# A change to a kernel

A Trainium2 kernel in Tile. Each change is traced through the code before it is run; then its result is given, and at the end why.

## The inputs

From the reference program:

~~~python
kernel_name = 'mk_flamingo_gated_d4_seqx_r8_c29ca9'
~~~

The reference program's inputs, by name, type and shape:

~~~text
x: float32 [16, 56, 256]
ctx_512: float32 [16, 1500, 64]
g_xattn: float32 [4]
g_ffn: float32 [4]
L0_xattn_Wq: float32 [256, 256]
L0_xattn_Wkv_expand: float32 [512, 64]
L0_xattn_Wout: float32 [256, 256]
L0_ffn_Wg: float32 [16, 256]
L0_ffn_W1: float32 [16, 176, 256]
L0_ffn_W2: float32 [16, 256, 176]
L0_ffn_W3: float32 [16, 176, 256]
L0_ffn_W1s: float32 [352, 256]
L0_ffn_W2s: float32 [256, 352]
L0_ffn_W3s: float32 [352, 256]
L1_xattn_Wq: float32 [2048, 256]
L1_xattn_w_kc_q: float32 [16, 128, 192]
L1_xattn_w_kc_kv: float32 [16, 128, 64]
L1_xattn_W_qr: float32 [16, 192, 64]
L1_xattn_W_kr: float32 [16, 64, 64]
L1_xattn_Wo: float32 [256, 2048]
L1_ffn_weight: float8_e4m3fn [256, 256]
L1_ffn_weight_scale: float32 []
L1_ffn_input_scale: bfloat16 []
L2_xattn_Wq: float32 [2048, 256]
L2_xattn_w_kc_q: float32 [16, 128, 192]
L2_xattn_w_kc_kv: float32 [16, 128, 64]
L2_xattn_W_qr: float32 [16, 192, 64]
L2_xattn_W_kr: float32 [16, 64, 64]
L2_xattn_Wo: float32 [256, 2048]
L2_ffn_router_w: float32 [256, 8]
L2_ffn_gate_w: float32 [8, 256, 512]
L2_ffn_up_w: float32 [8, 256, 512]
L2_ffn_down_w: float32 [8, 512, 256]
L3_xattn_Wq: float32 [2048, 256]
L3_xattn_w_kc_q: float32 [16, 128, 192]
L3_xattn_w_kc_kv: float32 [16, 128, 64]
L3_xattn_W_qr: float32 [16, 192, 64]
L3_xattn_W_kr: float32 [16, 64, 64]
L3_xattn_Wo: float32 [256, 2048]
L3_ffn_router_w: float32 [16, 256]
L3_ffn_expert_bias: float32 [16]
L3_ffn_gate_proj: float32 [16, 256, 224]
L3_ffn_up_proj: float32 [16, 256, 224]
L3_ffn_down_proj: float32 [16, 224, 256]
~~~

## The kernel

This version passes the check below. Parts that the changes do not touch are left out, as marked.

~~~python
from contextlib import ExitStack, contextmanager
import numpy as np
import concourse.bass as bass
import concourse.tile as tile
from concourse import mybir
from concourse._compat import with_exitstack
from concourse.masks import make_identity
F32 = mybir.dt.float32
BF16 = mybir.dt.bfloat16
I32 = mybir.dt.int32
U8 = mybir.dt.uint8
AF = mybir.ActivationFunctionType
# ... lines 13 to 15 left out
B, S, D = 16, 56, 256
L, DC = 1500, 64
H = 16
TP = 2 * S
# ... lines 20 to 22 left out
QT = 128
EPS = 1e-5
MOE = {0: (16, 88, 2, 4, 2, 22, 1), 2: (8, 128, 4, 1, 1, 6, 0), 3: (16, 112, 2, 4, 2, 22, 5)}
# ... lines 26 to 28 left out
C_U, C_BASE, C_J, C_D4, C_D1, C_ROW, C_C, C_E, C_CAND, C_P, C_M, C_N = 0, 112, 128, 132, 164, 172, 215, 217, 218, 219, 221, 223
# ... lines 30 to 33 left out
def bcast(ap, axis, n):
    ap = ap.unsqueeze(axis)
    shape = list(ap.shape)
    shape[axis] = n
    return ap.to_broadcast(shape)
@with_exitstack
def flamingo_kernel(ctx: ExitStack, tc: tile.TileContext, d: dict, out: bass.AP):
# ... lines 41 to 43 left out
    const = ctx.enter_context(tc.tile_pool(name="const", bufs=1))
    wpool = ctx.enter_context(tc.tile_pool(name="wpool", bufs=2))
    stat = ctx.enter_context(tc.tile_pool(name="stat", bufs=2))
    psm = ctx.enter_context(tc.tile_pool(name="psm", bufs=2, space=PSUM))
    in_order = tc.keep_in_program_order
# ... lines 49 to 51 left out
    def room(n):
        return misc()[:, 0:n] if lent[0] is None else lent[0][:, QT : QT + n]
# ... lines 54 to 57 left out
    def load_constants():
        in_order(nc.gpsimd.dma_start(small, d["small"]))
# ... lines 60 to 65 left out
    kv = const.tile([KP, NT, KC, 2, DC], F32, name="kv")
    small = const.tile([128, C_N], F32, name="small")
    xnT = const.tile([128, 2, NT, TP], F32, name="xnT")
    ones = const.tile([128, 128], F32, name="ones")
    nc.vector.memset(ones, 1.0)
    onesb = const.tile([128, 512], BF16, name="onesb")
    nc.vector.memset(onesb, 1.0)
    def occupy(n):
        ps = misc()
        for _ in range(n):
            in_order(nc.tensor.matmul(ps, onesb[:, 0:128], onesb, start=True, stop=True))
# ... lines 77 to 79 left out
    turned_kv = dram.tile([NT, 128, L], F32, name="turned_kv")
    def inverse_root(pool, var, n=1):
        v = pool.tile([TP, 2, n], F32, name="v")
        half = pool.tile([TP, n], I32, name="halfbits")
        y = pool.tile([TP, n], F32, name="y")
        in_order(nc.vector.tensor_scalar(v[:, 0], var, EPS, None, ALU.add))
        in_order(nc.vector.tensor_scalar(half, v[:, 0].bitcast(I32), 1, None, ALU.logical_shift_right))
        in_order(nc.vector.tensor_scalar(y.bitcast(I32), half, -1.0, float(0x5F3759DF), ALU.mult, ALU.add))
# ... lines 88 to 101 left out
    def rest_of(root):
        while True:
            try:
                next(root)
            except StopIteration as e:
                return e.value
    class Normed:
# ... lines 109 to 129 left out
        def turn(self, t, o=None):
# ... lines 131 to 134 left out
            in_order(nc.scalar.copy(xnT[:, :, t : t + 2, :] if o is None else o, ps))
    class Next:
        def __init__(self, l):
# ... lines 138 to 142 left out
            self.made = {}
        def absorb(self, *gs):
            todo = [absorbing(self.l, g, self.G, self.pool, self.made, in_order) for g in gs]
            while todo:
                todo = [a for a in todo if next(a, self) is not self]
        def tile(self, t):
            n = self.normed
            n.stats(t)
            if t % 2 == 0 and t > 0:
                n.apply(t - 2)
                n.turn(t - 2)
            if t % 2 == 1:
                n.root(t - 1)
# ... lines 156 to 162 stand in the diff
        room = {"wkc": 512, "wqr": 256}.get(name, size)
        w = wpool.tile([128, room], F32, tag=name, name=name)[0:p, 0:size]
        w = w.rearrange("p (n a) -> p n a", n=n) if len(rest) == 1 else w.rearrange("p (n a c) -> p n a c", n=n, a=rest[0])
# ... lines 166 to 181 stand in the diff
                ps = misc()[:, 0 : 2 * DQ].rearrange("p (j c) -> p j c", j=2)
                for j in range(2):
                    pin(nc.tensor.matmul(ps[:, j, :], wq[:, j, k * 128 : (k + 1) * 128], wkc[:, j, :], start=True, stop=True))
                pin(nc.scalar.copy(M[:, k, 0:256].rearrange("p (j c) -> p j c", j=2), ps[:, :, 0:128]))
                rest = M[:, k, 256:384].rearrange("p (b j c) -> p j b c", b=2, j=2)
                pin(nc.scalar.copy(rest, ps[:, :, 128:DQ].rearrange("p j (b c) -> p j b c", b=2)))
                yield
            ps = misc()
            for i in range(2):
                pin(nc.tensor.matmul(ps[:, i * 128 : (i + 1) * 128], wqr[:, 0, i, :], wkr[:, 0, :], start=True, stop=True))
            e = pool.tile([128, 2, 128], F32, name="er", bufs=bufs)
            pin(nc.scalar.copy(e.rearrange("p i c -> p (i c)"), ps[:, 0:256]))
            yield
            made[g] = M, e
        else:
            ps = misc()
            for i in range(2):
                for j in range(2):
# ... lines 200 to 211 stand in the diff
            mps = ps[:, 0:256].rearrange("p (k j c) -> p k j c", k=2, j=2)
            for k in range(2):
                for j in range(2):
                    pin(nc.tensor.matmul(mps[:, k, j, :], wq[:, j, k * 128 : (k + 1) * 128], f[:, j, :], start=True, stop=True))
            M = pool.tile([128, 2, 128], F32, name="M", bufs=bufs)
            pin(nc.scalar.copy(M.rearrange("p k c -> p (k c)"), ps[:, 0:256]))
            yield
            made[g] = M
        ps = misc()
# ... lines 221 to 224 left out
    def spread(qT, ps, g, half, scalar=False, pin=lambda i: i):
# ... lines 226 to 237 left out
    def queries(l, qT, G, pp, made):
        with ExitStack() as st:
            p1 = st.enter_context(tc.tile_pool(name=f"q{l}c", bufs=1, reuse_waits="tile"))
# ... lines 241 to 255 left out
            def project_roped(g, half, M):
                rs = []
                for c in range(3):
# ... lines 259 to 262 left out
                    r = pp.tile([128, 8, S], F32, name="r", bufs=5)
                    o = pp.tile([128, 8, S], F32, name="ro", bufs=3)
# ... lines 265 to 271 left out
            def project_turned(g, half, rs, e):
                ps = ps_q.tile([128, 4 * TP], F32, name="q_ps")
                nc.tensor.matmul(ps, e[:, 1, :], rs[2], start=True, stop=False, skip_group_check=True)
                for j in range(2):
                    nc.tensor.matmul(
                        ps[64 * j : 64 * j + 64, :], e[:, 0, j * DC : (j + 1) * DC], rs[j], start=False, stop=True, skip_group_check=True
                    )
                spread(qT, ps, g, half, scalar=True)
            n = len(made)
            before = None
            for g, half in [(g, half) for half in range(2) for g in range(n)] + [(g, half) for g in range(n, H // 2) for half in range(2)]:
                if g + 1 >= n and half == (0 if g >= n else 1) and g + 1 < H // 2:
                    for _ in absorbing(l, g + 1, G, pp, made, lambda i: i):
                        pass
                M = made[g]
                if l != 2 and (g, half) == (H // 2 - 1, 1):
                    continue
                if l == 2:
                    rs = project_roped(g, half, M[0])
                    if before:
                        project_turned(*before)
                    before = g, half, rs, M[1]
                else:
                    project(g, half, M)
            if before:
                project_turned(*before)
        def late():
# ... lines 299 to 302 left out
            for k in range(2):
                in_order(nc.tensor.matmul(ps, made[H // 2 - 1][:, k, :], xT[:, k, 4 * TP :], start=k == 0, stop=k == 1))
# ... lines 305 to 307 left out
    def attention_mha(router, roping, sh):
        with ExitStack() as st:
# ... lines 310 to 316 left out
            def load(name, shape, src, queue):
                w = ap1.tile(shape, F32, name=name)
                in_order(queue.dma_start(w, src))
                return w
            k0 = ap1.tile([TP, NT, DC], F32, name="k0")
# ... lines 322 to 326 left out
            wk = load("wk", [DC, 4, 128], d["L0_wk"], nc.scalar)
            load_x(2, nc.sync)
            wv = load("wv", [DC, D], d["L0_wv"], nc.scalar)
# ... lines 330 to 337 left out
            k0d = ap1.tile([DC, B, 2, S], F32, name="k0d")
# ... lines 339 to 346 left out
            for i in range(2):
                for b in range(2):
                    in_order(nc.gpsimd.tensor_copy(vbs[i][:, b, :, 32:34], bcast(small[0:TP, C_M : C_M + 2], 1, H // 2)))
# ... lines 350 to 352 left out
            for _ in range(6):
                next(clear)
            for half in range(2):
                ps = turns()
                for i in range(4):
                    in_order(nc.tensor.transpose(ps[0:DC, i * TP : (i + 1) * TP], k0[:, 4 * half + i, :], ident[0:TP, 0:TP]))
                o = k0d[:, 8 * half : 8 * half + 8]
                i = bcast(ps[0:DC, 0 : 4 * TP].rearrange("p (n s) -> p n s", s=S), 2, 2)
                in_order(nc.scalar.copy(o, i))
            made = {}
            def keys(t):
# ... lines 364 to 366 left out
                made["k", t] = ps
            def keep_keys(t):
                ps = made.pop(("k", t))
# ... lines 370 to 372 left out
            def make_values(t):
# ... lines 374 to 378 left out
                made["v", t] = ps
            def keep_values(t):
                pv = made.pop(("v", t)).rearrange("p (b g a c) -> p b g a c", b=2, g=H // 2, a=2)
                for a in range(2):
                    in_order(nc.scalar.activation(vbs[t % 2][:, :, :, 16 * a : 16 * a + 16], pv[:, :, :, a, :], AF.Copy, scale=small[0:TP, C_M + a : C_M + a + 1]))
# ... lines 384 to 483 left out
            def route(i, *phases):
                for k in phases:
                    if (i - k) % 2 == 0 and 0 <= (i - k) // 2 < len(batches):
                        next(batches[(i - k) // 2])
# ... lines 488 to 499 left out
            for i in range(NT + 1):
# ... lines 501 to 536 left out
                for _ in range(5):
                    next(clear, None)
# ... lines 539 to 545 left out
                if i == 4:
                    load_absorbed(1, 0)
                    load_absorbed(1, 1)
            return batches[2:]
    def attention_mla(l, nxt, router=None, behind=None, tail=None):
        with ExitStack() as st:
            if router is not None:
                router.load_weights()
            def keys_again(t):
                kvTs[t] = kp.tile([128, L], F32, name="kvT")
# ... lines 556 to 558 left out
            G = nxt.G
# ... lines 560 to 563 left out
            late = queries(l, qT, G, nxt.pool, nxt.made)
            if l == 2:
                nxt.stack.close()
            for g in range(2 if l < 3 else 0):
                load_absorbed(l + 1, g)
# ... lines 569 to 578 left out
            def keys(t, z):
# ... lines 580 to 583 left out
                if z == 0:
                    kvTs[t] = kp.tile([128, L], F32, name="kvT")
# ... lines 586 to 593 left out
            class Step:
# ... lines 595 to 606 left out
                def maxima0(self, z):
                    if z == 0:
                        self.part = ap.tile([QT, 3], F32, name="part")
                        self.nm = [ap.tile([QT, 1], F32, name=f"nm{b}") for b in range(2)]
                    in_order(nc.vector.tensor_reduce(self.part[:, z : z + 1], sp0[z][:, 0 : 4 * KP], AX.X, ALU.max))
                    if z == 2:
                        in_order(nc.vector.tensor_reduce(self.nm[0], self.part, AX.X, ALU.max, negate=True))
                def maxima1(self):
                    in_order(nc.vector.tensor_reduce(self.nm[1], sp1[:, :, 0 : 4 * KP], AX.XY, ALU.max, negate=True))
                def exps0(self):
                    self.p = [ap.tile([QT, L], F32, name=f"p{b}") for b in range(2)]
# ... lines 618 to 669 left out
                def keep(self):
# ... lines 671 to 681 left out
            def project(t):
# ... lines 683 to 689 left out
                if router is not None:
                    yield from router.token_tile(t)
                if tail is not None:
# ... lines 693 to 700 left out
            def go(slot):
                nonlocal wanted
                if wanted[0] == slot:
                    wanted = next(after, "none")
            for k in range(n + 2):
                new, turn, val = at(k), at(k - 1), at(k - 2)
                if k == 1:
                    for _ in late:
                        pass
                    if l != 2:
                        nxt.stack.close()
# ... lines 712 to 720 left out
                if k == 0:
                    late = late()
                    next(late, None)
# ... lines 724 to 727 left out
                if val:
                    val.values()
                    val.keep()
                for i in range(6):
# ... lines 732 to 736 left out
                    if i == 1:
                        if pending:
                            for _ in after:
                                pass
# ... lines 741 to 747 left out
                if tail is not None and k > 0:
                    next(behind, None)
                    next(behind, None)
# ... lines 751 to 753 left out
            for _ in after:
                pass
            after = pending
            if tail is None:
                for _ in after:
                    pass
            else:
                next(after)
                next(after)
            return after
    class Roping:
        def __init__(self, pool):
            self.cos = pool.tile([KP, KC, DC], F32, name="cos")
            self.sin = pool.tile([KP, KC, DC], F32, name="sin")
            self.rot = pool.tile([KP, KC, 2, DC], F32, name="rot")
# ... lines 769 to 773 left out
        def parts(self):
            hd = DC // 2
# ... lines 776 to 788 left out
    class Router:
        def __init__(self, l, keep, temporary):
            self.l, self.keep, self.temporary = l, keep, temporary
            self.pool = temporary.enter_context(tc.tile_pool(name=f"r{l}", bufs=1))
            self.n_e, _, _, self.top, self.fixed, self.n_t, _ = MOE[l]
            self.wr = keep.tile([128, 2, self.n_e], F32, name="wr")
            self.weight = keep.tile([TP, NT, self.top], F32, name="weight")
            if l == 3:
                self.bias = keep.tile([TP, self.n_e], F32, name="bias")
            self.total = None
# ... lines 799 to 807 stand in the diff
            l, n_e, top, pool = self.l, self.n_e, self.top, self.pool
            st = pool.tile([TP, 6], F32, name="st")
            mv = pool.tile([TP, 2], F32, name="mv")
            in_order(nc.vector.bn_stats(st, x[:, t, :]))
            in_order(nc.vector.bn_aggr(mv, st))
            rstd = yield from inverse_root(pool, mv[:, 1:2])
            xr = pool.tile([TP, top, DX], F32, name="xr")
            yield "X"
            in_order(nc.vector.tensor_scalar(xr[:, 0, 0:D], x[:, t, :], mv[:, 0:1], rstd, ALU.subtract, ALU.mult))
            yield "Z"
            c = C_D4 + 4 * t if top == 4 else C_D1 + t
            in_order(nc.gpsimd.tensor_copy(xr[:, :, D : D + 1], small[0:TP, c : c + top].unsqueeze(2)))
# ... lines 820 to 825 left out
            for j in range(1, top):
# ... lines 827 to 852 left out
            gt = pool.tile([TP, n_e, n_e], F32, name="gt")
            eq = pool.tile([TP, n_e, n_e], F32, name="eq")
            rank = pool.tile([TP, n_e], F32, name="rank")
            in_order(nc.vector.tensor_tensor(eq, others, mine, ALU.is_equal))
            in_order(nc.vector.tensor_tensor(gt, others, mine, ALU.is_gt))
            in_order(nc.gpsimd.tensor_tensor(eq, eq, tri[:, 0:n_e, 0:n_e], ALU.mult))
            in_order(nc.gpsimd.tensor_tensor(gt, gt, eq, ALU.add))
            yield "X"
            in_order(nc.vector.tensor_reduce(rank, gt, AX.X, ALU.add))
            sel = pool.tile([TP, n_e], BF16, name="sel")
            in_order(nc.vector.tensor_scalar(sel, rank, float(top), None, ALU.is_lt))
            total = pool.tile([TP, n_e], BF16, name="total", bufs=2)
            if t > 0:
                in_order(nc.vector.tensor_tensor(total, sel, self.total, ALU.add))
            else:
                in_order(nc.vector.tensor_copy(total, sel))
            yield "Z"
            before = room(n_e)[0:TP]
            in_order(nc.tensor.matmul(before, self.earlier, sel, start=True, stop=t == 0))
            if t > 0:
                in_order(nc.tensor.matmul(before, onesb[0:TP, 0:TP], self.total, start=False, stop=True))
            self.total = total
            place = pool.tile([TP, n_e], F32, name="place")
            in_order(nc.vector.tensor_tensor(place, before, small[0:TP, C_BASE : C_BASE + n_e], ALU.add))
            yield "E"
            is_j = pool.tile([TP, top, n_e], F32, name="is_j")
            prod = pool.tile([TP, top, n_e], F32, name="prod")
            slot = pool.tile([TP, top], F32, name="slot")
            sloti = pool.tile([TP, top], I32, name="sloti")
            in_order(nc.vector.tensor_tensor(is_j, bcast(rank, 1, top), bcast(small[0:TP, C_J : C_J + top], 2, n_e), ALU.is_equal))
            in_order(nc.vector.tensor_tensor(prod, is_j, bcast(place, 1, top), ALU.mult))
            in_order(nc.vector.tensor_reduce(slot, prod, AX.X, ALU.add))
            in_order(nc.vector.tensor_copy(sloti, slot))
            flat = rows.rearrange("a p c -> (a p) c")
            for j in range(top):
                i = nc.gpsimd.indirect_dma_start(
                    flat[0 : n_e * CT * 128, :], bass.IndirectOffsetOnAxis(ap=sloti[:, j : j + 1], axis=0), xr[:, j, :], None
                )
                for o in self.sent:
                    tc.declare_no_dep(i.ins, o.ins, reason="different rows: a place is given once")
                self.sent.append(i)
                in_order(i)
            in_order(nc.vector.tensor_tensor(is_j, is_j, bcast(p, 1, top), ALU.mult))
            in_order(nc.vector.tensor_reduce(self.weight[:, t, :], is_j, AX.X, ALU.add))
# ... lines 897 to 904 stand in the diff
                in_order(nc.vector.bn_aggr(mv[:, u, :], st[:, u, :]))
                yield
            rstd = inverse_root(pool, mv[:, :, 1], n)
            next(rstd)
            next(rstd)
            yield
            rstd = rest_of(rstd)
            xr = tmp("xr", top, DX, bufs=2)
# ... lines 913 to 918 left out
            for u in range(n):
# ... lines 920 to 923 left out
                in_order(nc.gpsimd.tensor_copy(xr[:, u, :, D : D + 1], small[0:TP, c : c + top].unsqueeze(2)))
# ... lines 925 to 929 left out
                    in_order(nc.tensor.matmul(lg[:, u, :], xnT[:, k, t + u, :], self.wr[:, k, :], start=k == 0, stop=k == 1))
            yield
            p, top_p, sum_p = tmp("p", n_e), tmp("top_p"), tmp("sum_p")
            in_order(nc.vector.tensor_reduce(top_p, lg, AX.X, ALU.max))
            in_order(nc.vector.tensor_tensor(p, lg, bcast(top_p, 2, n_e), ALU.subtract))
            in_order(nc.scalar.activation(p, p, AF.Exp))
            yield
            in_order(nc.vector.tensor_reduce(sum_p, p, AX.X, ALU.add))
# ... lines 938 to 944 stand in the diff
            in_order(nc.vector.tensor_tensor(gt, gt, eq, ALU.add))
            in_order(nc.vector.tensor_reduce(rank, gt, AX.X, ALU.add))
            yield
            for u in range(n):
# ... lines 949 to 955 stand in the diff
                    in_order(nc.vector.tensor_copy(total[:, u], sel[:, u]))
                else:
                    in_order(nc.vector.tensor_tensor(total[:, u], sel[:, u], so_far[u], ALU.add))
                so_far.append(total[:, u])
            self.total = so_far[n]
# ... lines 961 to 974 stand in the diff
            in_order(nc.vector.tensor_copy(sloti, slot))
            flat = rows.rearrange("a p c -> (a p) c")
            for u in range(n):
                for j in range(top):
                    i = nc.gpsimd.indirect_dma_start(
                        flat[0 : n_e * CT * 128, :], bass.IndirectOffsetOnAxis(ap=sloti[:, u, j : j + 1], axis=0), xr[:, u, j, :], None
                    )
                    for o in self.sent:
                        tc.declare_no_dep(i.ins, o.ins, reason="different rows: a place is given once")
                    self.sent.append(i)
                    in_order(i)
            in_order(nc.vector.tensor_tensor(is_j, is_j, bcast(p, 2, top), ALU.mult))
            in_order(nc.vector.tensor_reduce(self.weight[:, t : t + n, :], is_j, AX.X, ALU.add))
            yield "end"
# ... lines 989 to 1000 stand in the diff
            in_order(nc.vector.tensor_copy(rep, bcast(self.total, 2, CT)))
            yield
            ps = misc()
            in_order(nc.tensor.matmul(ps[0:n_c, 0:1], rep.rearrange("p e c -> p (e c)"), ones[0:TP, 0:1], start=True, stop=True))
            left = pool.tile([n_c, 2], F32, name="left")
            in_order(nc.vector.tensor_scalar(left[:, 0:1], ps[0:n_c, 0:1], small[0:n_c, c_c : c_c + 1], None, ALU.subtract))
            in_order(nc.vector.tensor_scalar(left[:, 1:2], left[:, 0:1], 0.0, None, ALU.is_gt))
            yield
            ps = misc()
            in_order(nc.tensor.matmul(ps[0:n_c, 0:1], small[0:n_c, C_U : C_U + n_c], left[:, 1:2], start=True, stop=True))
            hot = pool.tile([n_c, 2, n_t], F32, name="hot")
            pos = pool.tile([n_c, 1], F32, name="pos")
            in_order(nc.vector.tensor_copy(pos, ps[0:n_c, 0:1]))
            in_order(nc.vector.tensor_scalar(hot[:, 0, :], small[0:n_c, C_ROW : C_ROW + n_t], pos, left[:, 1:2], ALU.is_equal, ALU.mult))
            in_order(nc.vector.tensor_scalar(hot[:, 1, :], hot[:, 0, :], left[:, 0:1], None, ALU.mult))
            yield
            ps = misc()
            for i, c in enumerate((C_E, C_CAND)):
                in_order(nc.tensor.matmul(ps[0:1, i * 64 : i * 64 + n_t], small[0:n_c, c : c + 1], hot[:, 0, :], start=True, stop=True))
            in_order(nc.tensor.matmul(ps[0:1, 128:129], ones[0:n_c, 0:1], left[:, 1:2], start=True, stop=True))
            self.tab = keep.tile([1, 2, n_t], I32, name="tab")
            in_order(nc.vector.tensor_copy(self.tab, ps[0:1, 0:128].rearrange("p (i n) -> p i n", i=2)[:, :, 0:n_t]))
            self.live = keep.tile([1, 1], I32, name="live")
            in_order(nc.vector.tensor_copy(self.live, ps[0:1, 128:129]))
            ps = misc()
            in_order(nc.tensor.matmul(ps[:, 0:n_t], ones[0:n_c, :], hot[:, 1, :], start=True, stop=True))
            self.mask = keep.tile([128, n_t], F32, name="mask")
            in_order(nc.vector.tensor_scalar(self.mask, ps[:, 0:n_t], small[:, C_P : C_P + 1], FAR, ALU.is_le, ALU.mult))
            yield
        def finish_weights(self):
            if self.l == 3:
# ... lines 1032 to 1034 left out
                nc.vector.tensor_tensor(self.weight, self.weight, bcast(red, 2, self.top), ALU.mult)
# ... lines 1036 to 1042 left out
    def moe(r, nxt=None, tail=None, rest=None, sh=None):
        l = r.l
        n_e, ft, nf, top, fixed, n_t, sure = MOE[l]
# ... lines 1046 to 1049 left out
        with ExitStack() as st:
            right = st.enter_context(ExitStack())
            side = {"side": "right"} if l == 0 else {}
            def pool(name, bufs, **kw):
                stack = right if "side" in kw else st
                return stack.enter_context(tc.tile_pool(name=f"f{l}{name}", bufs=bufs, reuse_waits="tile", **kw))
            pw, pp = pool("w", 6 if l == 3 else 4, **side), pool("", 3, **side)
# ... lines 1057 to 1067 left out
            def load_weights(i):
# ... lines 1069 to 1074 left out
                in_order(nc.sync.dma_start(wgu, d[f"L{l}_wgu"][bass.ds(at, 1)].rearrange("o p k s f -> p (o k) (s f)")))
                in_order(nc.sync.dma_start(wd, d[f"L{l}_wd"][bass.ds(at, 1)].rearrange("o p n c -> p (o n) c")))
# ... lines 1077 to 1090 left out
            def turn(i, xt):
# ... lines 1092 to 1094 left out
                xT = pp.tile([128, 2, 128], F32, name="xT")
                in_order(nc.scalar.copy(xT.rearrange("p k c -> p (k c)"), ps[:, 0:256]))
                to = pp.tile([128, 1], I32, name="to", bufs=5)
                in_order(nc.vector.tensor_scalar(to, xt[:, D : D + 1], mask_of(i), None, ALU.add))
                return xT, to
            def hidden(xT, wgu):
# ... lines 1101 to 1107 left out
                act = pp.tile([128, ff], F32, name="act")
                in_order(nc.scalar.activation(act, g, AF.Silu))
                in_order(nc.vector.tensor_tensor(act, u, act, ALU.mult))
                return act
            def turn_hidden(h):
# ... lines 1113 to 1115 left out
                hT = pp.tile([ft, nf, 128], F32, name="hT")
                in_order(nc.vector.tensor_copy(hT.rearrange("p n c -> p (n c)"), ps[0:ft, 0 : nf * 128]))
                return hT
            flat = results.rearrange("t j c -> (t j) c")
            sent = []
            def down(hT, wd, to):
                ps = ps_o.tile([128, D], F32, name="y_ps")
                for f in range(nf):
                    in_order(nc.tensor.matmul(ps, hT[:, f, :], wd[:, f, :], start=f == 0, stop=f == nf - 1))
                y = pp.tile([128, D], F32, name="y", bufs=6)
                in_order(nc.scalar.copy(y, ps))
                i = nc.gpsimd.indirect_dma_start(
                    flat, bass.IndirectOffsetOnAxis(ap=to[:, 0:1], axis=0), y, None, bounds_check=B * S * top - 1, oob_is_err=False
                )
                for o in sent:
                    tc.declare_no_dep(i.ins, o.ins, reason="different rows: a token's choice has one place")
                sent.append(i)
                in_order(i)
            between = []
            if l == 0:
                sh.begin(pool, ps_h, ps_o, side)
# ... lines 1137 to 1158 stand in the diff
                r.fixed_masks()
                table = r.table()
            by_pe = {0: tuple(range(NT)), 2: (), 3: (0, 2, 4, 5, 6)}[l]
            diag = {}
            def tiles(lo, hi, during=None):
                loads = {}
                def prefetch(i):
                    if i < hi and i not in loads:
# ... lines 1167 to 1178 left out
                        hTs[i - 1] = turn_hidden(hs.pop(i - 1))
                    if i + 1 < hi:
                        xs[i + 1] = turn(i + 1, loads.pop(i + 1))
                    if i >= lo + 2:
                        down(hTs.pop(i - 2), load_weights(i - 2)[1], xs.pop(i - 2)[1])
                    if during:
                        during(i)
            def during(i):
# ... lines 1187 to 1195 stand in the diff
                    next(rest, None)
                if i % 4 == 3 and between:
                    for work in between.pop(0):
                        work()
                every, ahead = (1, n_sure - 4 - i) if l == 0 else (2, n_sure - 3 - i)
                if ahead >= 0 and ahead % every == 0 and ahead // every < len(by_pe):
                    t = by_pe[len(by_pe) - 1 - ahead // every]
                    diag[t] = pd.tile([TP, top, TP], F32, name=f"diag{t}")
                    for j in range(top):
                        in_order(nc.gpsimd.tensor_scalar(diag[t][:, j, :], ident[0:TP, 0:TP], r.weight[:, t, j : j + 1], None, ALU.mult))
# ... lines 1206 to 1219 stand in the diff
                r.finish_weights()
                occupy(14 if l == 3 else 8)
# ... lines 1222 to 1237 stand in the diff
            for t in range(NT):
                back.append(pt.tile([TP, top, D], F32, name="back"))
                in_order(nc.sync.dma_start(back[t], flat[t * TP * top : (t + 1) * TP * top].rearrange("(p j) c -> p j c", j=top)))
            occupy({0: 4, 2: 20, 3: 30}[l])
            sums = {}
            def add_up(t):
                if t not in by_pe:
                    return
# ... lines 1246 to 1249 left out
                for j in range(top):
                    in_order(nc.tensor.matmul(ps, diag[t][:, j, :], back[t][:, j, :], start=j == 0, stop=j == top - 1))
# ... lines 1252 to 1254 left out
            for t in range(NT):
# ... lines 1256 to 1260 left out
                else:
                    for j in range(top):
# ... lines 1263 to 1265 left out
                if nxt:
                    nxt.tile(t)
                if l == 2 and t in (2, 4):
                    occupy(8)
    class Shared:
        def __init__(self, keep):
            self.w = [
                (keep.tile([128, 2, 2, 176], F32, name=f"swgu{e}"), keep.tile([88, 2, D], F32, name=f"swd{e}")) for e in range(2)
# ... lines 1274 to 1278 left out
        def begin(self, pool, ps_h, ps_o, side):
            self.ps_h, self.ps_o = ps_h, ps_o
            self.pp = pool("s", 2, **side)
        def parts(self, e, half):
            wgu, wd = self.w[e]
            made = {}
            def multiply(f):
                if f == 0:
                    made["hT"] = self.pp.tile([88, 2, 4 * TP], F32, name="shT")
                made[f] = []
                for s in range(2):
                    ps = self.ps_h.tile([88, 4 * TP], F32, tag="gu_ps", name="sgu_ps")
                    for k in range(2):
                        in_order(nc.tensor.matmul(
                            ps,
                            wgu[:, k, s, f * 88 : (f + 1) * 88],
                            xnT[:, k, 4 * half : 4 * half + 4, :].rearrange("p t c -> p (t c)"),
                            start=k == 0,
                            stop=k == 1,
# ... lines 1298 to 1306 stand in the diff
                    in_order(nc.tensor.matmul(ps, made["hT"][:, f, v * TP : (v + 1) * TP], wd[:, f, :], start=f == 0, stop=f == 1))
                t = 4 * half + v
                in_order(nc.vector.scalar_tensor_tensor(x[:, t, :], ps, gates[0:TP, 4:5], x[:, t, :], ALU.mult, ALU.add))
# ... lines 1310 to 1316 stand in the diff
            in_order(nc.sync.dma_start(wb, d["L1_w8"].rearrange("(k p) o -> p k o", p=128)))
            si = p1.tile([128, 1], BF16, name="si")
            in_order(nc.sync.dma_start(sc[:, 0:1], d["L1_weight_scale"].to_broadcast([128, 1])))
            in_order(nc.sync.dma_start(si, d["L1_input_scale"].to_broadcast([128, 1])))
            wi = p1.tile([128, 2, D], I32, name="wi")
            mag = p1.tile([128, 2, D], I32, name="mag")
            bits = p1.tile([128, 2, D], I32, name="bits")
            tmp = p1.tile([128, 2, D], F32, name="tmp")
# ... lines 1325 to 1336 left out
            in_order(nc.vector.tensor_scalar(tmp, mag, 8.0, None, ALU.is_lt))
            yield
            in_order(nc.vector.tensor_tensor(w8, w8, tmp, ALU.mult))
# ... lines 1340 to 1342 left out
            in_order(nc.vector.tensor_scalar(tmp, wi, 128.0, -2.0, ALU.is_ge, ALU.mult))
            yield
            in_order(nc.vector.scalar_tensor_tensor(w8b, tmp, 1.0, w8, ALU.add, ALU.mult))
# ... lines 1346 to 1354 left out
    def fp8_tile(t, w8, sc, pool):
# ... lines 1356 to 1378 left out
        in_order(nc.vector.tensor_scalar(c.bitcast(I32), v.bitcast(I32), 0x7F800000, None, ALU.bitwise_and))
# ... lines 1380 to 1386 left out
        ps = room(D)[0:TP]
# ... lines 1388 to 1398 left out
    def routed(l):
        with tc.tile_pool(name=f"r{l}c", bufs=1) as keep, ExitStack() as temporary:
            yield Router(l, keep, temporary)
    with tc.tile_pool(name="rope", bufs=1) as rope, routed(0) as r:
        roping, sh = Roping(rope), Shared(rope)
        tail = attention_mha(r, roping, sh)
        nxt = Next(1)
        moe(r, nxt, tail, roping.parts, sh)
    with ExitStack() as keep:
        f1w = keep.enter_context(tc.tile_pool(name="f1w", bufs=1, reuse_waits="tile"))
        matrix = f1w.tile([128, 2, D], BF16, name="w8b"), f1w.tile([128, 4], F32, name="sc")
        parts8 = keep.enter_context(tc.tile_pool(name="f1c", bufs=1, reuse_waits="tile"))
        left = attention_mla(1, nxt, behind=fp8_matrix(*matrix), tail=lambda t: fp8_tile(t, *matrix, parts8))
        nxt.whole.close()
        nxt = Next(2)
        nxt.absorb(0, 1)
# ... lines 1415 to 1417 left out
        nxt.absorb(2, 3)
        for _ in left:
            pass
    with routed(2) as r:
        attention_mla(2, nxt, r)
        nxt.whole.close()
        nxt = Next(3)
        moe(r, nxt)
    with routed(3) as r:
        attention_mla(3, nxt, r)
        nxt.whole.close()
# ... lines 1429 to 1436 left out
def _constants():
    sin_k, cos_k = _rope_tables(L, DC)
# ... lines 1439 to 1445 left out
    small = np.zeros((128, C_N), np.float32)
    p = np.arange(128)
    small[:, C_U : C_U + TP] = p[:, None] < np.arange(TP)[None, :]
    small[:, C_BASE : C_BASE + 16] = np.arange(16) * CT * 128
    small[:, C_J : C_J + 4] = np.arange(4)
    token = np.arange(NT)[None, :] * TP + p[:, None]
    small[:, C_D4 : C_D4 + 32] = (token[:, :, None] * 4 + np.arange(4)).reshape(128, 32)
    small[:, C_D1 : C_D1 + 8] = token
    small[:, C_ROW : C_ROW + 43] = np.arange(43)
    for fixed in (1, 2):
        small[:, C_C + 2 - fixed] = np.where(p % CT < fixed, 1.0e6, p % CT * 128)
    small[:, C_E] = p // CT
    small[:, C_CAND] = p
    small[:, C_P], small[:, C_P + 1] = p, p + 128
    small[:, C_M] = p < S
    small[:, C_M + 1] = (p >= S) & (p < TP)
    return {
        "small": small,
        "sin_k": sin_k.reshape(KP, KC, DC),
        "cos_k": cos_k.reshape(KP, KC, DC),
# ... lines 1466 to 1470 left out
def _gate_up(gate, up):
    e, _, f = gate.shape
    return np.stack([gate.reshape(e, 2, 128, f), up.reshape(e, 2, 128, f)], axis=3).transpose(0, 2, 1, 3, 4)
def _down(w, ft):
    e, f, _ = w.shape
# ... lines 1476 to 1478 left out
def _arrange(i):
    a = {
        "x": i["x"].reshape(B * S, D),
        "ctx": i["ctx_512"].reshape(NT, 2, KP, KC, DC).transpose(0, 2, 3, 1, 4),
        "keys0": i["ctx_512"].reshape(NT, 2, L, DC)[:, :, 0:S].transpose(1, 2, 0, 3),
# ... lines 1484 to 1486 left out
    wkv = i["L0_xattn_Wkv_expand"].reshape(2, H, 16, DC)
    wide = np.zeros((H, 32, D + DC), np.float32)
# ... lines 1489 to 1491 left out
    a["L0_wk"] = wide.reshape(512, -1)[:, D:].T.reshape(DC, 4, 128)
    a["L0_wv"] = wkv[1].reshape(D, DC).T
    a["L0_wo"] = _rows(i["L0_xattn_Wout"].T)
    for l in (1, 2, 3):
        p = f"L{l}_xattn_"
        a[f"L{l}_wq"] = i[p + "Wq"].reshape(H, 128, D).transpose(1, 0, 2)
        wkc = i[p + "w_kc_q"]
        if l == 2:
            order = np.concatenate([np.arange(0, 64), np.arange(96, 160), np.arange(64, 96), np.arange(160, 192)])
            a[f"L{l}_wkc"] = wkc.transpose(1, 0, 2)[:, :, order]
        else:
            a[f"L{l}_wkc"] = wkc.transpose(2, 0, 1).reshape(2, 96, H, 128).transpose(1, 2, 0, 3)
        wqr = i[p + "W_qr"]
        if l == 2:
            wqr = wqr[:, order, :].reshape(8, 2, DQ, 64).transpose(1, 3, 0, 2)
            both = np.zeros((2, 64, 8, 2, 128), np.float32)
            both[:, :, :, 0, :] = wqr[..., 0:128]
            for j in range(2):
                both[j, :, :, 1, :].reshape(64, 8, 2, 2, 32)[:, :, :, j, :] = wqr[j, ..., 128:].reshape(64, 8, 2, 32)
            a[f"L{l}_wqr"] = both.reshape(128, 8, 2, 128)
        else:
            a[f"L{l}_wqr"] = wqr.reshape(H, 2, 96, 64).transpose(2, 0, 1, 3)
# ... lines 1514 to 1516 left out
        a[f"L{l}_wkr"] = blocks.reshape(128, 8, 128)
        a[f"L{l}_wkv"] = i[p + "w_kc_kv"].transpose(1, 0, 2)
        a[f"L{l}_wo"] = i[p + "Wo"].T.reshape(H, 128, D).transpose(1, 0, 2)
# ... lines 1520 to 1536 left out
def kernel(**inputs):
# ... lines 1538 to 1542 left out
    d = {
        k: nc.dram_tensor(f"in_{k}", v.shape, mybir.dt.from_np(v.dtype), kind="ExternalInput").ap()
# ... lines 1545 to 1551 left out
~~~

## The check

Each version is built for the chip and then run in the instruction-level simulator with its race detector on. The run must end, and the outputs must be finite and agree with the reference within bounds. A version can fail by a data race, a semaphore race, a deadlock, NaN or inf, wrong values, a read of memory that it has not written, or a refusal by the build. The simulator fills memory that was never written with NaN and refuses most reads of bytes that still belong to an earlier tile. Tile gives a tile its slot at its first write; tiles of one tag take their slots in the order in which the code first writes them, while other ready work may be reordered; a deadlock over slots is found when the kernel is built.

## Change 1, to the kernel above

~~~diff
--- before.py
+++ after.py
@@ -156,7 +156,7 @@
             if t == NT - 1:
                 n.apply(t - 1)
                 n.turn(t - 1)
-    def load_heads(name, src, g):
+    def load_heads(name, src, g, wpool=wpool):
         p, m, *rest = src.shape
         n = m // (H // 2)
         size = n * int(np.prod(rest))
@@ -166,16 +166,16 @@
         in_order(nc.sync.dma_start(w, src[:, n * g : n * g + n]))
         return w
     loaded = {}
-    def load_absorbed(l, g):
+    def load_absorbed(l, g, *pool):
         loaded[l, g] = [
-            load_heads(n, d[f"L{l}_{n}"], g)
+            load_heads(n, d[f"L{l}_{n}"], g, *pool)
             for n in ("wqr", "wkr", "wkc", "wq", "wkv", "wo")
         ]
     def absorbing(l, g, G, pool, made, pin):
         if (l, g) not in loaded:
             load_absorbed(l, g)
         wqr, wkr, wkc, wq, wkv, wo = loaded.pop((l, g))
-        bufs = {1: 4, 2: 5, 3: 4}[l]
+        bufs = {1: 5, 2: 5, 3: 4}[l]
         if l == 2:
             M = pool.tile([128, 2, 3 * 128], F32, name="Mr", bufs=bufs)
             for k in range(2):
@@ -200,12 +200,12 @@
                     pin(nc.tensor.matmul(
                         ps[64 * j : 64 * j + 64, 0:128], wqr[:, j, i, :], wkc[:, j, i, :], start=i == 0, stop=i == 1, skip_group_check=True
                     ))
-            e = pool.tile([128, 128], F32, name="e")
+            e = pool.tile([128, 128], F32, name="e", bufs=3)
             pin(nc.scalar.copy(e, ps[:, 0:128]))
             yield
             ps = misc()
             pin(nc.tensor.matmul(ps[:, 0 : 2 * DC], e, wkr[:, 0, :], start=True, stop=True))
-            f = pool.tile([128, 2, DC], F32, name="f")
+            f = pool.tile([128, 2, DC], F32, name="f", bufs=3)
             pin(nc.vector.tensor_copy(f.rearrange("p j c -> p (j c)"), ps[:, 0 : 2 * DC]))
             yield
             ps = misc()
@@ -799,9 +799,8 @@
             self.sent = []
         def load_weights(self):
             in_order(nc.gpsimd.dma_start(self.wr, d[f"L{self.l}_wr"]))
-            if self.l > 0:
-                self.earlier = self.keep.tile([TP, TP], BF16, name="earlier")
-                in_order(nc.gpsimd.tensor_copy(self.earlier, small[0:TP, C_U : C_U + TP]))
+            self.earlier = self.keep.tile([TP, TP], BF16, name="earlier")
+            in_order(nc.gpsimd.tensor_copy(self.earlier, small[0:TP, C_U : C_U + TP]))
             if self.l == 3:
                 in_order(nc.gpsimd.dma_start(self.bias, d["L3_bias"].to_broadcast([TP, self.n_e])))
         def token_tile(self, t):
@@ -897,8 +896,8 @@
             yield "end"
         def token_tiles(self, t, n):
             n_e, top, pool = self.n_e, self.top, self.pool
-            def tmp(name, *shape, **kw):
-                return pool.tile([TP, 2, *shape], F32, name=name, **kw)[:, 0:n]
+            def tmp(name, *shape, type=F32, **kw):
+                return pool.tile([TP, 2, *shape], type, name=name, **kw)[:, 0:n]
             st, mv = tmp("st", 6), tmp("mv", 2)
             for u in range(n):
                 in_order(nc.vector.bn_stats(st[:, u, :], x[:, t + u, :]))
@@ -938,7 +937,7 @@
             in_order(nc.vector.reciprocal(sum_p, sum_p))
             in_order(nc.vector.tensor_tensor(p, p, bcast(sum_p, 2, n_e), ALU.mult))
             mine, others = bcast(p, 3, n_e), bcast(p, 2, n_e)
-            gt, eq, rank, sel = tmp("gt", n_e, n_e), tmp("eq", n_e, n_e), tmp("rank", n_e), tmp("sel", n_e)
+            gt, eq, rank, sel = tmp("gt", n_e, n_e), tmp("eq", n_e, n_e), tmp("rank", n_e), tmp("sel", n_e, type=BF16)
             in_order(nc.vector.tensor_tensor(eq, others, mine, ALU.is_equal))
             in_order(nc.vector.tensor_tensor(gt, others, mine, ALU.is_gt))
             in_order(nc.vector.tensor_tensor(eq, eq, bcast(tri, 1, n), ALU.mult))
@@ -949,7 +948,7 @@
                 in_order(nc.scalar.copy(xr[:, u, 1:top, 0:D], bcast(xr[:, u, 0, 0:D], 1, top - 1)))
             yield
             in_order(nc.vector.tensor_scalar(sel, rank, float(top), None, ALU.is_lt))
-            total = tmp("total", n_e, bufs=2)
+            total = tmp("total", n_e, type=BF16, bufs=2)
             so_far = [self.total]
             for u in range(n):
                 if so_far[u] is None:
@@ -961,14 +960,14 @@
             yield
             before = misc()[0:TP, 0 : n * n_e].rearrange("p (u e) -> p u e", u=n)
             for u in range(n):
-                in_order(nc.tensor.matmul(before[:, u, :], small[0:TP, C_U : C_U + TP], sel[:, u, :], start=True, stop=so_far[u] is None))
+                in_order(nc.tensor.matmul(before[:, u, :], self.earlier, sel[:, u, :], start=True, stop=so_far[u] is None))
                 if so_far[u] is not None:
-                    in_order(nc.tensor.matmul(before[:, u, :], ones[0:TP, 0:TP], so_far[u], start=False, stop=True))
+                    in_order(nc.tensor.matmul(before[:, u, :], onesb[0:TP, 0:TP], so_far[u], start=False, stop=True))
             yield
             is_j, prod = tmp("is_j", top, n_e), tmp("prod", top, n_e)
             place, slot = tmp("place", n_e), tmp("slot", top)
             in_order(nc.vector.tensor_tensor(is_j, bcast(rank, 2, top), bcast(bcast(small[0:TP, C_J : C_J + top], 2, n_e), 1, n), ALU.is_equal))
-            sloti = pool.tile([TP, 2, top], I32, name="sloti")[:, 0:n]
+            sloti = pool.tile([TP, 2, top], I32, name="sloti", bufs=2)[:, 0:n]
             in_order(nc.vector.tensor_tensor(place, before, bcast(small[0:TP, C_BASE : C_BASE + n_e], 1, n), ALU.add))
             in_order(nc.vector.tensor_tensor(prod, is_j, bcast(place, 2, top), ALU.mult))
             in_order(nc.vector.tensor_reduce(slot, prod, AX.X, ALU.add))
@@ -989,12 +988,13 @@
         def fixed_masks(self):
             n_e = self.n_e
             ps = misc()[:, 0:n_e]
-            in_order(nc.tensor.matmul(ps, (onesb if self.l > 0 else ones)[0:TP, 0:128], self.total, start=True, stop=True))
+            in_order(nc.tensor.matmul(ps, onesb[0:TP, 0:128], self.total, start=True, stop=True))
             self.fixed_mask = self.keep.tile([128, n_e, self.fixed], F32, name="fmask")
             for c in range(self.fixed):
                 in_order(nc.vector.tensor_scalar(self.fixed_mask[:, :, c], ps, small[:, C_P + c : C_P + c + 1], FAR, ALU.is_le, ALU.mult))
         def table(self):
-            n_e, n_t, pool, keep = self.n_e, self.n_t, self.pool, self.keep
+            n_e, n_t, keep = self.n_e, self.n_t, self.keep
+            pool = keep if self.l == 0 else self.pool
             n_c = n_e * CT
             c_c = C_C + 2 - self.fixed
             rep = pool.tile([TP, n_e, CT], F32, name="rep")
@@ -1137,22 +1137,32 @@
                 now = [part for e in range(2) for part in sh.parts(e, 0)]
                 between = [part for e in range(2) for part in sh.parts(e, 1)]
                 before, last = tail
+                now[0][0]()
                 next(last)
                 next(before)
                 next(last)
                 next(before)
-                now[0][0]()
+                next(last)
                 next(before)
-                for _ in range(4):
-                    next(last)
-                now[1][0]()
-                for _ in range(3):
-                    next(last)
                 next(last)
                 next(last)
+                now[1][0]()
+                next(last)
+                next(last)
+                now[0][1]()
+                now[1][1]()
+                next(last)
+                next(last)
+                next(last)
+                now[0][2]()
+                now[1][2]()
+                next(last)
+                now[4][0]()
+                now[2][0]()
+                now[5][0]()
+                now[3][0]()
                 r.fixed_masks()
-                for _ in r.table():
-                    pass
+                table = r.table()
             else:
                 for i in range(3):
                     load_weights(i)
@@ -1187,9 +1197,11 @@
                 if i == n_sure - 2:
                     tc.mark_branch_hint_location(f"few{l}", "LikelyTaken", [mybir.EngineType.PE])
                     in_order(Placed(nc.cur_bb.bb.instructions[-1]))
+                if l == 0 and i == 8:
+                    load_absorbed(1, 2, wx)
                 if l == 2 and i == 3:
                     load_absorbed(3, 2)
-                if l > 0 and i > 0:
+                if i > 0:
                     next(table, None)
                 if rest:
                     next(rest, None)
@@ -1206,14 +1218,15 @@
             if l == 0:
                 for i in range(4):
                     load_weights(i)
-                for part in now[0:2]:
-                    part[1]()
-                for part in now[2:]:
-                    for work in part:
+                for part in now[4:6]:
+                    for work in part[1:]:
                         work()
+                for part in now[6:]:
+                    part[0]()
                 r.temporary.close()
                 rest = rest()
                 pd = pool("d", 1)
+                wx = pool("x", 1)
                 r.finish_weights()
             else:
                 pd = pool("d", 1)
@@ -1222,16 +1235,15 @@
                 if l == 2:
                     nxt.absorb(0)
             tiles(0, n_sure, during)
-            if l > 0:
-                for _ in table:
-                    pass
+            for _ in table:
+                pass
             for _ in rest or ():
                 pass
             live = nc.values_load(r.live[0:1, 0:1], min_val=0, max_val=n_t, skip_runtime_bounds_check_because="a count of the tiles")
             with tc.If(live > sure, label=f"few{l}"):
                 tiles(n_sure, n_fixed + n_t)
             if nxt:
-                nxt.absorb(*((0, 1) if l == 0 else (1, 2)))
+                nxt.absorb(*((0, 1, 2) if l == 0 else (1, 2)))
             right.close()
             pt = pool("t", NT, **side)
             back = []
@@ -1298,9 +1310,10 @@
                         ))
                     made[f].append(ps)
             def activate(f):
-                act = self.pp.tile([88, 4 * TP], F32, name="sact")
-                in_order(nc.scalar.activation(act, made[f][0], AF.Silu))
-                in_order(nc.vector.tensor_tensor(made["hT"][:, f, :], made[f][1], act, ALU.mult))
+                made["act", f] = self.pp.tile([88, 4 * TP], F32, name="sact")
+                in_order(nc.scalar.activation(made["act", f], made[f][0], AF.Silu))
+            def gate(f):
+                in_order(nc.vector.tensor_tensor(made["hT"][:, f, :], made[f][1], made["act", f], ALU.mult))
             def down(v):
                 ps = self.ps_o.tile([TP, D], F32, tag="y_ps", name="sy_ps")
                 for f in range(2):
@@ -1310,7 +1323,7 @@
             def both(v):
                 down(v)
                 down(v + 1)
-            return [[lambda f=f: multiply(f), lambda f=f: activate(f)] for f in range(2)] + [[lambda v=v: both(v)] for v in (0, 2)]
+            return [[lambda f=f: multiply(f), lambda f=f: activate(f), lambda f=f: gate(f)] for f in range(2)] + [[lambda v=v: both(v)] for v in (0, 2)]
     def fp8_matrix(w8b, sc):
         with tc.tile_pool(name="f1d", bufs=1, side="right", reuse_waits="tile") as p1:
             wb = p1.tile([128, 2, D], U8, name="wb")
~~~

### Trace

1. Hunks in order.
- `load_heads`, `load_absorbed`: optional pool argument.
- `absorbing`: `M` bufs for l=1 go 4→5; `e`, `f` get `bufs=3`.
- `load_weights`: `earlier` (BF16) is now made for l=0 too.
- `tmp`: dtype argument; `sel`, `total` become BF16.
- `token_tiles`: `before` matmuls take `self.earlier`, `onesb`; `sloti` gets `bufs=2`.
- `fixed_masks`: always `onesb`.
- `table`: temporaries from `keep` for l=0.
- `moe` l=0 opening: reordered `next` and `now` calls; `table` stays a generator.
- `during`: `load_absorbed(1, 2, wx)` at i=8; `table` stepped for l=0.
- l=0 block: rest of `now`; new pool `wx`.
- After `tiles`: `table` drained; `absorb(0, 1, 2)`.
- `parts`: `activate` split into `activate` and `gate`; tags `gu_ps` (PSUM), `sact`, `shT`, `y_ps`.

2. BF16 operands. Both matmuls pair BF16 with BF16: `self.earlier` with `sel`, `onesb[0:TP, 0:TP]` with `so_far[u]`. `sel` holds 0 or 1. `total` sums one `sel` per token tile, and NT = 16·56/112 = 8, so it is at most 8, exact in BF16. Larger counts form in fp32 PSUM. `earlier` copies `small`, loaded in `load_constants`; the l=0 call of `load_weights` is left out, and it must already precede the `self.wr` matmuls. `token_tile` uses the same written-bits pattern, and for u=1 the `start=True` comes after the u=0 group has finished. No fault.

3. Index map of `now`. `parts` returns four lists, so `now[0]`, `now[1]` = expert 0, f=0,1, each [multiply, activate, gate]. `now[2]` = both(0), `now[3]` = both(2). `now[4]`, `now[5]` = expert 1, f=0,1; `now[6]`, `now[7]` = its downs. `made` is separate per `parts` call.

4. New order: mul(0,0), mul(0,1), act(0,0), act(0,1), gate(0,0), gate(0,1), mul(1,0), both(0), mul(1,1), both(2). Later `part[1:]` gives act(1,0), gate(1,0), act(1,1), gate(1,1), then `now[6][0]`, `now[7][0]`. Each of the 16 callables runs once. Both gates of an expert precede its downs, so `hT[:, 0]` and `hT[:, 1]` are written before the read. The `between` parts run `for work in between.pop(0)`, which takes all three callables in order.

5. Do `sact` and `shT` have enough slots? `self.pp = pool("s", 2)`. `sact` is live twice, at act(0,0) and act(0,1); both are released by the gates before act(1,0). `shT` of expert 0 is read until both(2), and that of expert 1 is first written at gate(1,0): two tiles in two slots. Closed.

6. `gu_ps` pressure. The old code issued `now[0][0]()` and `now[1][0]()` before any activate, so four tiles were wanted ahead of their readers. The new code holds four at act(0,0). mul(1,0) and mul(1,1) follow gate(0,1), which frees all four, so the peak is again four. The bufs of `ps_h` are left out. With only two slots, the old order already had mul f=1 on PE ahead of router matmuls that the Vector engine needed before the multiply that frees a slot. The passing code therefore implies more than two slots, and room for four is likely. The readers of expert 1's tiles come after `fixed_masks`, whose matmul uses `misc`, not `gu_ps`. No cycle forms.

7. Count of generator steps. Old `next(last)`: 1+1+4+3+2 = 11, `next(before)`: 3. New `next(last)`: 1+1+1+2+2+3+1 = 11, `next(before)`: 3. Equal, so no `StopIteration` is added and both reach `"end"` as before.

8. Order of `before` against `last`. Printed yields of `token_tiles`: bn_aggr ×2, root, logits, Exp, rank, copies, total, `before`, end: 10, two more left out, 12 in all. So `last` has had one step, and `before` has three steps left: total, `before` matmuls, slots. The new order ends `before` after the third `next(last)`, one step later than the old, long before `last` reads `self.total` (its tenth step).

9. Does the third step of `last` overwrite a tile that `before` still needs? The pool has `bufs=1`. `before`'s last step reads `rank`, `p`, `xr` and the PSUM `before`. The third step of `last` is either the root step (`v`, `halfbits`, `y`) or the hidden one. `xr` has `bufs=2`, while `p` is written after the logits yield, at step five or later. `misc` has two slots. `before` takes one in its second step and frees it in its third; one `next(last)` in between can take at most the other, on the printed lines. Whether the hidden lines 913 to 929 write `xnT` or take `misc` there is not shown.

10. mul(0,0) moves ahead of the first `next(last)`. It reads `xnT[:, k, 0:4]`, tiles 0 to 3. `tail` is `batches[2:]`, tiles 4 to 7, so tiles 0 to 3 were turned by batches 0 and 1. The down steps write `x[:, t]` for t=0..3, and `last` reads t=6,7. Disjoint.

11. Deferred `table`. It starts at i=1, after `r.temporary.close()`, and `rep`, `left`, `hot`, `pos` now come from `keep`, which is open. Its first line reads `self.total`, a tile of `self.pool`, the pool `r0` entered on `temporary`. `fixed_masks` reads it before the close; `tensor_copy(rep, bcast(self.total, 2, CT))` now comes after it. Does another pool hold it? `tmp` is `pool.tile` with `pool = self.pool`, and `self.total = so_far[n]` is `total[:, u]`. `table = r.table()` runs no line of the body, and no `next(table)` stands before `r.temporary.close()`. The first is `if i > 0: next(table, None)` inside `tiles`. The read is traced after its pool is closed, on every schedule.

12. Consequence. After the close, `pd`, the new `wx` and the pool stack can take the bytes of `r0`. For l>0 `table` uses `self.pool` during `tiles`, so that pool stays open. For l=0 the printed close precedes the read. The tile has been released with its pool, so either tracing refuses an access to it, or the read runs unordered with the new owners' writes. The Trainium skill does not say which. A released tile is known while tracing, before any run.

13. Remaining places. `wx` holds one set of six weights, consumed by absorb(2); three interleaved groups need three `e` and three `f`, given by `bufs=3`. `wpool` holds groups 0 and 1 in its two slots. The group 2 load lies outside the `If` when `n_sure` > 8; `n_sure` is left out but likely 16·2+1 = 33. SBUF growth: `wx` is some 8 KiB per partition, plus small tiles; the total cannot be formed.

14. Weighing. Steps 2 to 10 and 13 close. Step 11 is certain: `self.total` is read after `r.temporary.close()`. The first stage to meet it is the build, which should refuse use of a tile from a closed pool. Should it pass there, a stale read or a race on reused bytes follows. Forecast: refusal by the build.

Verdict before the run: the build refuses it (chance of passing: 14 in 100).

### Result

The version deadlocked.

~~~text
DeadlockException: Deadlock detected!
  line 1561, in kernel: with tile.TileContext(nc) as tc:
~~~

## Trying a fix

Step 11. The deadlock shown at line 1561, without naming a tile, is likely that step's late read: the copy into `rep` holds `self.total`'s release, which owners of `r0`'s bytes await. The repair traces that only read before `r.temporary.close()`; one early `next(table)` does so.

~~~diff
--- before.py
+++ after.py
@@ -1164,4 +1164,5 @@
                 r.fixed_masks()
                 table = r.table()
+                next(table)
             else:
                 for i in range(3):
~~~

The first table step copies `self.total` into `rep`, which lies in `keep`; every later step reads only `keep`, constants and PSUM. No access to `r0` is then traced after its close, so its release waits for nothing later. The remaining steps still run during the tiles. Open risks are the left-out `ps_h` count, the space for `wx`, and a second slot wait among the new orders. Since the printed orders show no other cycle, passing is more likely than not. Chance of passing: 77 in 100.

The patched version passed the check.

The run confirms that one early `next(table)` clears the deadlock. It does not show which work waited on the release, and the patched version was not run on a chip. The patch cures the fault for the check and gives up only the overlap of the table's first copy with the tiles. That no other access to `r0` follows its close rests partly on left-out lines. No run tested the other hunks alone.

## Why change 1 failed

The rule that decides is that a tile's last reader must not be pinned behind work that waits for that tile's bytes; tracing the reader before its pool closes is a way to keep to it. That the late read is the fault comes from the code and from the run of the patched version; the wait behind it is inferred. Before the change, `for _ in r.table(): pass` ran every step of the generator ahead of `r.temporary.close()`, so the read of `self.total` always came first. The copy is pinned by `in_order`, and it likely stands behind work that waits for bytes of the closed pool, while their release waits for the copy. The early step ends at the first `yield`, after the read.

On a chip. The build stops while the instructions are being ordered, so no program exists and nothing reaches a chip.

The trace in hindsight. Step 11 found the right line. Step 12 went wrong: "either tracing refuses an access to it, or the read runs unordered with the new owners' writes." It took these for the only two outcomes, and step 14 then forecast a refusal.

The third outcome was left out: Tile still tracks the late read, and the scheduler, it seems, cannot order it against the release. The printed code allowed for it. The copy is wrapped in `in_order`, and `pd` and `wx` open between the close and the copy. Their printed first writes come after the copy, though, for `wx` at `i == 8` and for `pd` late in the tiles, so neither is shown to be the work that waits; that work may stand in left-out lines. The check also states that a deadlock over slots is found when the kernel is built.

Step 14 also counted steps 9 and 13 as closed, though step 9 left the hidden lines open and step 13 could not form the total of SBUF. The counts 11, 3 and 16 hold. No second fault showed in the run of the patched version.

To carry over. When a generator that was drained at once becomes deferred, check every tile that its steps read, not only those it allocates, against the close of that tile's pool. In this kernel an `in_order` read after the close showed as a deadlock at build, not as a refusal or a race.
